# A change to a kernel

A Trainium2 kernel in raw Bass. Each change is traced through the code before it is run; then its result is given, and at the end why.

## The inputs

The reference program's inputs, by name, type and shape:

~~~text
x: float32 [64, 32, 256]
ctx_1024: float32 [64, 257, 256]
L0_xattn_Wk: float32 [256, 256]
L0_xattn_Wv: float32 [256, 256]
L0_xattn_bv: float32 [256]
L0_xattn_Wq: float32 [256, 256]
L0_xattn_bq: float32 [256]
L0_xattn_Wo: float32 [256, 256]
L0_xattn_bo: float32 [256]
L0_attn_w_qkv: float32 [256, 3072]
L0_attn_w_gate: float32 [256, 1024]
L0_attn_w_out: float32 [1024, 256]
L0_ffn_gate_w: float32 [8, 256]
L0_ffn_w1: float32 [8, 1024, 256]
L0_ffn_w2: float32 [8, 256, 1024]
L0_ffn_w3: float32 [8, 1024, 256]
~~~

## The kernel

This version passes the check below. Parts that the changes do not touch are left out, as marked.

~~~python
from contextlib import ExitStack
import numpy as np
import concourse.bass as bass
from concourse import mybir
F32 = mybir.dt.float32
F32R = mybir.dt.float32r
I32 = mybir.dt.int32
U32 = mybir.dt.uint32
ALU = mybir.AluOpType
ACT = mybir.ActivationFunctionType
AX = mybir.AxisListType
P = 128
B, T, D = 64, 32, 256
S = 257
DC = D // P
BT = P // T
NT = B // BT
# ... lines 18 to 21 left out
E, HID = 8, 1024
HC = HID // P
TOP = 2
SLOT_TILES = (TOP * NT * P + E * (P - 1)) // P
SLOTS = SLOT_TILES * P
TW = SLOT_TILES + SLOT_TILES % 2
MAXT = NT
# ... lines 29 to 32 left out
C_TWOS = C_MASK + T
C_LOW = C_TWOS + P
C_ONES = C_LOW + P
C_BATCH = C_ONES + P
C_IOTA = C_BATCH + BT
C_STEP = C_IOTA + E
C_TILE = C_STEP + MAXT
C_I128 = C_TILE + TW
C_ID1 = C_I128 + P
# ... lines 42 to 44 left out
C_END = C_ID2 + TOP * NT
def constants():
# ... lines 47 to 51 left out
    c[:, C_LOW:C_LOW + P] = p[:, None] < p[None, :]
    c[:, C_ONES:C_ONES + P] = 1.0
    c[:, C_BATCH:C_BATCH + BT] = p[:, None] // T == np.arange(BT)[None, :]
    c[:, C_IOTA:C_IOTA + E] = np.arange(E)
    c[:, C_STEP:C_STEP + MAXT] = P * np.arange(MAXT)
    c[:, C_TILE:C_TILE + TW] = np.arange(TW)
    c[:, C_I128:C_I128 + P] = p[None, :]
# ... lines 59 to 61 left out
    c[:, C_ID2:C_ID2 + TOP * NT] = p[:, None] + P * (np.arange(TOP * NT)[None, :] // TOP) + 1
    return c
def wait(eng, sem, value):
    if isinstance(value, int) and value <= 0:
        return
    eng.wait_ge(sem, value)
# ... lines 68 to 80 left out
def build(nc, ctx, a, out):
    BASE = 16512
    TOP_ADDR = 229344
    EXP_BYTES = 2 * DC * HID * 4
    W13_AT = TOP_ADDR - E * EXP_BYTES
    EARLY = 2
    LATE_AT = W13_AT + EARLY * EXP_BYTES
    slab = ctx.enter_context(nc.sbuf_tensor("slab", [P, (TOP_ADDR - BASE) // 4], F32))
    at = {"low": BASE, "late": LATE_AT}
    def place(name, shape, dtype=F32, where="low"):
        n = 4
        for d in shape[1:]:
            n *= d
        t = nc.alloc_sbuf_tensor_at(name, shape, dtype, offset=at[where])
        at[where] += (n + 31) // 32 * 32
        return t
    con = place("con", [P, C_END])
# ... lines 98 to 103 left out
    tile_e = place("tile_e", [P, SLOT_TILES], I32)
    slot_row = place("slot_row", [P, SLOT_TILES], I32)
    slot_w = place("slot_w", [P, SLOT_TILES])
    experts_at = at["low"]
    x_all = place("x_all", [P, NT, D])
    gw = place("gw", [P, DC, E])
    W_OUT_AT = at["low"]
    w_out_hi = nc.alloc_sbuf_tensor_at("w_out_hi", [P, FC, D], F32R, offset=at["low"])
    w_out = place("w_out", [P, FC, D])
    shared = at["low"]
    w13 = nc.alloc_sbuf_tensor_at("w13", [P, E, 2, DC, HID], F32, offset=W13_AT)
    ident = con[:, C_ID:C_ID + P]
    ones = con[:, C_ONES:C_ONES + P]
    wa_hi = nc.alloc_sbuf_tensor_at("wa_hi", [P, DC, 4 * HF], F32R, offset=TOP_ADDR - 2 * DC * 4 * HF * 4)
    wa_lo = nc.alloc_sbuf_tensor_at("wa_lo", [P, DC, 4 * HF], F32R, offset=TOP_ADDR - DC * 4 * HF * 4)
    SW = 512
    NPIECE = DC * 4 * HF // SW
    assert NPIECE == NT
# ... lines 122 to 127 left out
    ctx_n1 = nc.alloc_sbuf_tensor_at("ctx_n1", [P, BT, KC, D], F32, offset=W13_AT)
# ... lines 129 to 140 left out
    bias = place("bias", [P, D])
# ... lines 142 to 155 left out
    assert at["low"] <= W13_AT and at["late"] <= TOP_ADDR - 2 * DC * 4 * HF * 4, (at, W13_AT)
    at["low"], at["late"] = shared, LATE_AT
# ... lines 158 to 163 left out
    assert at["late"] <= TOP_ADDR - 2 * DC * 4 * HF * 4
    in_slot = nc.alloc_sbuf_tensor_at("in_slot", [P, NT * TOP, P], F32R, offset=at["low"])
    qT = place("qT", [P, FC, 2 * P])
    kT = place("kT", [P, FC, 2 * P])
    in_tile = nc.alloc_sbuf_tensor_at("in_tile", [P, NT * TOP, TW], F32, offset=at["low"])
    cmp2_at = at["low"] + 4 * NT * TOP * TW
    v_sb = place("v_sb", [P, 2, HF])
    what_id = nc.alloc_sbuf_tensor_at("what_id", [P, NT * TOP, TW], F32R, offset=at["low"])
    what_w = nc.alloc_sbuf_tensor_at("what_w", [P, NT * TOP, 2, TW], F32R, offset=at["low"] + 4 * NT * TOP * TW)
    gol_at = at["low"]
# ... lines 174 to 179 stand in the diff
    xn2 = place("xn2", [P, 2, D])
    XN_T = NT - 2 * 2
    xn3_first = nc.alloc_sbuf_tensor_at("xn3_first", [P, XN_T, D], F32, offset=W13_AT)
    xn3_last = nc.alloc_sbuf_tensor_at("xn3_last", [P, NT - XN_T, D], F32, offset=gol_at)
    def xn3(t):
        return xn3_first[:, t, :] if t < XN_T else xn3_last[:, t - XN_T, :]
# ... lines 186 to 192 stand in the diff
    sq3 = place("sq3", [P, 2])
    rstd3 = place("rstd3", [P, 2])
    sc = place("sc", [P, NT, E])
    m8 = place("m8", [P, NT, 8])
    i8 = place("i8", [P, NT, 8], U32)
    pick = place("pick", [P, NT * TOP])
    chosen = place("chosen", [P, NT * TOP, E])
    both = place("both", [P, NT, E])
    tiles = [place(f"tiles{i}", [P, 4 + E]) for i in range(2)]
    rank = place("rank", [P, NT * TOP])
    lead = place("lead", [P, NT * TOP])
    inf = place("inf", [P, NT * TOP])
    tilef = place("tilef", [P, NT * TOP])
    dv = place("dv", [P, NT])
    spare = place("spare", [P, SLOT_TILES])
    assert at["low"] <= W13_AT, (at, W13_AT)
    at["low"] = cmp2_at
    e1 = place("e1", [P, NT])
    e1p = place("e1p", [P, NT])
    top_w = place("top_w", [P, NT, TOP])
# ... lines 213 to 219 stand in the diff
    pos_in = place("pos_in", [P, NT * TOP], I32)
    tef = place("tef", [P, SLOT_TILES])
    assert at["low"] <= cmp2_at + 4 * (2 * HF - NT * TOP * TW)
    at["low"] = experts_at
    w_hi = place("w_hi", [P, 6, PC], F32R)
    w_lo = place("w_lo", [P, 6, PC], F32R)
    xs_sb = place("xs_sb", [P, D])
    xh = place("xh", [P, DC, P], F32R)
    xl = place("xl", [P, DC, P], F32R)
    h_sb = place("h_sb", [P, HID])
    hh = place("hh", [P, HC, P], F32R)
    hl = place("hl", [P, HC, P], F32R)
    w2_sb = place("w2_sb", [P, HC, D])
    y_sb = place("y_sb", [P, D])
    assert at["low"] <= W13_AT, (at, W13_AT)
    ps = ctx.enter_context(nc.psum_tensor("ps", [P, 8, 512], F32))
    xn_d = nc.dram_tensor("xn_d", ((NT + 1) * P, D), F32, kind="Internal").ap()
    def sem(name):
        return ctx.enter_context(nc.semaphore(name))
    l_con, l_wqk, l_wx, l_wo, l_z = (sem(n) for n in ("l_con", "l_wqk", "l_wx", "l_wo", "l_z"))
    XQ = 4
    FIRST_LN = (slice(0, NT // XQ), slice(NT // XQ, NT))
    LN2_T = NT - BT
    SECOND_LN = (slice(0, LN2_T), slice(LN2_T, NT))
    l_x = [sem(f"l_x{q}") for q in range(XQ)]
    l_stage = [sem("l_stage0"), sem("l_stage1")]
    l_ctxT = [sem("l_ctxT0"), sem("l_ctxT1")]
    l_ctxN = [sem(f"l_ctxN{i}") for i in range(NBUF)]
    l_w13 = sem("l_w13")
    s_st, s_var, s_part, s_sqrt, s_rstd, s_bvb, s_mm, s_ev, s_zero, s_split_hi, s_split_lo = (
        sem(n) for n in ("s_st", "s_var", "s_part", "s_sqrt", "s_rstd", "s_bvb", "s_mm", "s_ev", "s_zero", "s_split_hi", "s_split_lo"))
    (x_ln, x_tr, x_xnT, x_qk, x_qkT, x_sc, x_max, x_nmax, x_exp, x_plast, x_pt, x_pT, x_pv, x_norm, x_ct, x_cT,
     x_out, x_bias, x_x1, x_bn) = (sem("x_" + n) for n in (
         "ln", "tr", "xnT", "qk", "qkT", "sc", "max", "nmax", "exp", "plast", "pt", "pT", "pv", "norm", "ct", "cT",
         "out", "bias", "x1", "bn"))
    (a_ln, a_tr, a_hi, a_lo, a_qk, a_neg, a_e, a_qku, a_gt, a_gtu, a_v, a_vu, a_sc, a_att, a_den, a_de, a_rec, a_norm,
     a_num, a_o, a_y, a_x2, a_bn) = (sem("a_" + n) for n in (
         "ln", "tr", "hi", "lo", "qk", "neg", "e", "qk_used", "gate", "gate_used", "v", "v_used", "sc", "att", "den",
         "de", "rec", "norm", "num", "o", "y", "x2", "bn"))
    a_gh, a_gl, a_wh, a_wl, a_wr = (sem("a_" + n) for n in ("gate_hi", "gate_lo", "w_out_hi", "w_out_lo", "w_out_round"))
    (g_part, g_var, g_sq, g_rs, g_ln, g_tr, g_xT, g_mm, g_sc, g_max, g_idx, g_keep) = (sem("g_" + n) for n in (
# ... lines 261 to 267 stand in the diff
         "xs", "xtr", "xh", "xl", "up", "dn", "uhi", "ulo", "dhi", "dlo", "silu", "h", "t", "hh", "hl",
         "y", "st"))
    f_w2 = [sem("f_w2a"), sem("f_w2b")]
    block = ctx.enter_context(nc.Block())
    @block.sync
    def _(sp):
        def weight(buf, name, done):
            sp.dma_start(buf[:, :, :], a[name].rearrange("(c p) n -> p c n", p=P)).then_inc(done, 16)
        def load_x(q):
            ts = slice(q * NT // XQ, (q + 1) * NT // XQ)
            sp.dma_start(x_all[:, ts, :], a["x"][:, ts, :]).then_inc(l_x[q], 16)
# ... lines 279 to 284 left out
        sp.dma_start(con[:, :], a["con"]).then_inc(l_con, 16)
# ... lines 286 to 314 left out
        for e in range(E // 2, E):
# ... lines 316 to 323 left out
        def load_w2(t):
            e = sp.value_load(tile_e[0:1, bass.ds(t, 1)], min_val=0, max_val=E - 1)
# ... lines 326 to 336 left out
    def _(pool):
# ... lines 338 to 344 left out
        with pool.Fori(0, NT // 2) as i:
            for p in range(2):
# ... lines 347 to 349 left out
                pool.tensor_tensor(row, row, bias[:, :], ALU.add).then_inc(x_bias, 1)
# ... lines 351 to 353 left out
                pool.tensor_tensor(lo_all[:, bass.ds(t * SW, SW)], stage[:, p, :],
                                   hi_all[:, bass.ds(t * SW, SW)].bitcast(F32), ALU.subtract).then_inc(s_split_lo, 1)
        for r in range(NT // 2):
            rows = slice(2 * r * P, (2 * r + 2) * P)
# ... lines 358 to 360 left out
            pool.dma_start(xn_d[rows, :].rearrange("(t p) d -> p t d", p=P), xn3_round(r)).then_inc(
                g_keep if 2 * r < XN_T else g_keep2, 16)
        def gather(t):
            if not valid(t, SLOT_TILES):
                return
            wait(pool, f_xtr, t)
            pool.indirect_dma_start(xs_sb[:, :], None, xn_d, bass.IndirectOffsetOnAxis(slot_row[:, t:t + 1], 0)).then_inc(f_xs, 16)
# ... lines 368 to 373 stand in the diff
            if not valid(t, SLOT_TILES):
                return
            pool.wait_ge(f_y, t + 1)
            wait(pool, f_st, 16 * t)
            pool.indirect_dma_start(out, bass.IndirectOffsetOnAxis(slot_row[:, t:t + 1], 0), y_sb[:, :], None,
                                    compute_op=ALU.add).then_inc(f_st, 16)
        gather(0)
# ... lines 381 to 385 left out
    def _(pe):
# ... lines 387 to 411 left out
        pe.matmul(ps[:, 3, 0:D], ones[0:1, :], bor[0:1, :], start=False, stop=True).then_inc(s_mm, 1)
# ... lines 413 to 499 left out
        def across(bank, f):
            for half in range(2):
                cols = slice(f + half * P, f + (half + 1) * P)
                for dc in range(DC):
                    m = mm3(ps[:, bank, half * 2 * P:(half + 1) * 2 * P], wa_hi[:, dc, cols], wa_lo[:, dc, cols],
                            xT_hi[:, dc, :], xT_lo[:, dc, :], dc == 0, dc == DC - 1)
            return m
        def a_qks(r, ns):
            for n in ns:
# ... lines 509 to 513 left out
        def a_gates(r, ns=range(4)):
            for n in ns:
# ... lines 516 to 528 left out
        def a_scores(r, s):
            wait(pe, a_qku, 8 * r + 8)
            wait(pe, a_o, 8 * r)
            for c in range(FC):
                for b in range(BT):
                    tok = slice(s * P + b * T, s * P + (b + 1) * T)
                    for h in range(2):
                        rows = slice(h * HD, (h + 1) * HD)
# ... lines 537 to 541 left out
        def a_dens(r):
            wait(pe, a_att, 2 * r + 2)
            for s in range(2):
                pe.matmul(ps[:, 4 + s, :], con[:, C_TWOS:C_TWOS + P], att[:, s, :, :, :].rearrange("p c h t -> p (c h t)"),
                          start=True, stop=True).then_inc(a_den, 1)
        def a_nums(r, s):
            wait(pe, a_norm, 2 * r + s + 1)
            wait(pe, a_x2, r)
            wait(pe, a_vu, 4 * r + 4)
            wait(pe, a_o, 8 * r + 4 * s)
            for c in range(FC):
                for h in range(2):
                    for b in range(BT):
                        rows = slice(b * T, (b + 1) * T)
                        m = pe.matmul(ps[h * HD:(h + 1) * HD, 4 + b, (s * FC + c) * T:(s * FC + c + 1) * T],
                                      v_sb[rows, s, (2 * c + h) * HD:(2 * c + h + 1) * HD], att[rows, s, c, h, :],
                                      start=True, stop=True, tile_position=(b * T, h * HD))
            m.then_inc(a_num, 1)
        def a_proj(r, u, s):
            wait(pe, a_o, 8 * r + 8)
            wait(pe, a_gl, 4 * r + 2 * s + 2)
            wait(pe, a_wr, 4)
            rows = slice(s * P, (s + 1) * P)
            for c in range(FC):
                m = mm3(ps[:, 6, s * D:(s + 1) * D], goh[:, c, rows], gol[:, u, c, rows], w_out_hi[:, c, :], w_out_lo[:, c, :],
                        c == 0, c == FC - 1)
            if s == 1:
                m.then_inc(a_y, 1)
        def astep(r, u):
# ... lines 571 to 577 left out
            for s in range(2):
                if before:
                    a_nums(r - 1, s)
# ... lines 581 to 587 left out
            for s in range(2):
                if before:
                    a_proj(r - 1, 1 - u, s)
                a_scores(r, s)
        def g_trs(r):
            wait(pe, g_ln, 2 * r + 2)
            wait(pe, a_gtu, 2 * NT)
            wait(pe, g_xT, r - 1)
            for dc in range(DC):
                for s in range(2):
                    m = pe.transpose(ps[:, r % 2, dc * 2 * P + s * P:dc * 2 * P + (s + 1) * P],
                                     xn3(2 * r + s)[:, dc * P:(dc + 1) * P], ident)
            m.then_inc(g_tr, 1)
        def g_logits(r):
            wait(pe, g_xT, r + 1)
            bank = 2 if 2 * r < LATE_T else 3
            for s in range(2):
                t = 2 * r + s
                for dc in range(DC):
# ... lines 607 to 644 stand in the diff
        pe.wait_ge(l_wo, 32)
        wait(pe, a_lo, 1)
        a_qks(0, range(0, 2))
        xstep(NT, 0)
        a_qks(0, range(2, 4))
        xstep(NT + 1, 1)
        a_qks(0, range(4, 6))
# ... lines 652 to 660 stand in the diff
                m = pe.matmul(ps[:, 6, 0:TW], in_slot[:, n, :], what_id[:, n, :], start=n == 0, stop=n == TOP * NT - 1)
        m.then_inc(r_rows, 1)
        for q in range(TOP * NT // 4):
            if q % 4 == 0:
                pe.wait_ge(r_what, 2 * (q // 4 + 1))
            for n in range(4 * q, 4 * q + 4):
                m = pe.matmul(ps[:, 7, 0:2 * TW], in_slot[:, n, :], what_w[:, n, :, :].rearrange("p k t -> p (k t)"),
                              start=n == 0, stop=n == TOP * NT - 1)
        m.then_inc(r_tab, 1)
        def xtr(t):
# ... lines 671 to 674 left out
            for dc in range(DC):
                m = pe.transpose(ps[:, 6, dc * P:(dc + 1) * P], xs_sb[:, dc * P:(dc + 1) * P], ident)
            m.then_inc(f_xtr, 1)
        def up(t):
# ... lines 679 to 681 left out
            for c in range(4):
                wait(pe, f_silu if c % 2 == 0 else f_h, 2 * t - 1 + c // 2)
                wait(pe, f_ulo, 4 * t + c + 1)
                for dc in range(DC):
                    cols = slice(dc * 512, (dc + 1) * 512)
                    m = mm3(ps[:, c, :], xh[:, dc, :], xl[:, dc, :], w_hi[:, c, cols], w_lo[:, c, cols],
                            dc == 0, dc == DC - 1)
                m.then_inc(f_up, 1)
        def down(t):
# ... lines 691 to 694 left out
            for c in range(HC):
# ... lines 696 to 698 left out
                cols = slice(c % (HC // 2) * D, (c % (HC // 2) + 1) * D)
                m = mm3(ps[:, 7, 0:D], hh[:, c, :], hl[:, c, :], w_hi[:, 4 + half_, cols], w_lo[:, 4 + half_, cols],
# ... lines 701 to 724 left out
    def _(act):
        def deviation(n, ts, k):
            act.wait_ge(s_var, k + 1)
            act.activation(rstd[n][:, ts], rstd[n][:, ts], ACT.Sqrt, bias=eps[:, 0:1]).then_inc(s_sqrt, 1)
# ... lines 729 to 736 left out
        act.activation(bias[:, :], ps[:, 3, 0:D], ACT.Copy).then_inc(s_ev, 3)
# ... lines 738 to 743 left out
        def qk_ev(t, p):
# ... lines 745 to 748 left out
            for dc in range(DC):
                m = act.activation(qkT[:, p, dc, :], ps[:, 3, dc * P:(dc + 1) * P], ACT.Identity, bias=c_qk[:, dc:dc + 1])
            m.then_inc(x_qkT, 1)
        def exp(t, p):
# ... lines 753 to 756 left out
            act.activation(prob[:, p, 0:S], ps[:, p, 0:S], ACT.Exp, bias=nmx[:, p, :], scale=D ** -0.5,
# ... lines 758 to 791 left out
        def elu_parts(r, ns):
            for n in ns:
                wait(act, a_qk, 8 * r + n + 1)
                wait(act, a_e, 8 * r + n - 1)
                act.activation(neg[:, n % 2, :], ps[:, n % 4, :], ACT.Relu, scale=-1.0).then_inc(a_neg, 1)
                wait(act, a_neg, 8 * r + n + 1)
                wait(act, a_qku, 8 * r + n - 1)
                act.activation(ex[:, n % 2, :], neg[:, n % 2, :], ACT.Exp, scale=-1.0).then_inc(a_e, 1)
# ... lines 800 to 808 left out
        def gated_hi(r, u, s):
            wait(act, a_o, 8 * r + 4 * s + 4)
            wait(act, a_y, r)
            rows = slice(s * P, (s + 1) * P)
            for k in range(2):
                cs = slice(4 * k, 4 * k + 4)
                act.activation(goh[:, cs, rows], goT[:, u, cs, rows], ACT.Copy).then_inc(a_gh, 1)
        def den_ev(r):
            for s in range(2):
                wait(act, a_den, 2 * r + s + 1)
                act.activation(den[:, s, :], ps[:, 4 + s, :], ACT.Identity, bias=con[:, C_EPS2:C_EPS2 + 1]).then_inc(a_de, 1)
        def gates(r, u, ns=range(4)):
            for n in ns:
                wait(act, a_gt, 4 * r + n + 1)
                wait(act, a_y, r - 1)
                act.activation(goT[:, u, 2 * n:2 * n + 2, :].rearrange("p c n -> p (c n)"), ps[:, n, :], ACT.Tanh,
                               scale=0.5).then_inc(a_gtu, 1)
# ... lines 826 to 830 left out
        def g_sqrt(r):
            if not valid(r, NR):
                return
            wait(act, g_var, r + 1)
            act.activation(rstd3[:, :], rstd3[:, :], ACT.Sqrt, bias=eps[:, 0:1]).then_inc(g_sq, 1)
        def g_xT_ev(r):
            wait(act, g_tr, r + 1)
            wait(act, g_mm, r - 1)
            act.activation(xT3[:, r % 2, :, :], ps[:, r % 2, :].rearrange("p (c d) -> p c d", c=DC), ACT.Copy).then_inc(g_xT, 1)
        def astep(r, u):
# ... lines 841 to 849 left out
                values(r, s)
            if r == NR - 1:
                gates(r, u, range(3, 4))
            a_hi_ev(r + 1)
            if r == 0:
                deviation(1, SECOND_LN[1], len(FIRST_LN) + 1)
                w_out_round()
# ... lines 857 to 871 stand in the diff
        xstep(NT, 0)
        elu_parts(0, range(2, 6))
        for r in range(NR):
            astep(r, r % 2)
# ... lines 876 to 881 stand in the diff
            for c in cs:
                wait(act, f_up, 4 * (t - 1) + c + 1)
                act.activation(w_hi[:, c, :].rearrange("p (c n) -> p c n", c=DC),
                               w13[:, bass.ds(e, 1), c % 2, :, c // 2 * 512:(c // 2 + 1) * 512].rearrange("p a c n -> p (a c) n"),
                               ACT.Copy).then_inc(f_uhi, 1)
        def down_hi(t):
            if not valid(t, SLOT_TILES):
# ... lines 889 to 906 left out
        def y_ev(t):
# ... lines 908 to 911 left out
            act.activation(y_sb[:, :], ps[:, 7, 0:D], ACT.Identity, scale=slot_w[:, bass.ds(t, 1)]).then_inc(f_y, 1)
# ... lines 913 to 917 left out
        def expert(t):
            return act.value_load(tile_e[0:1, bass.ds(t, 1)], min_val=0, max_val=E - 1) if valid(t, SLOT_TILES) else None
# ... lines 920 to 931 left out
        act.wait_ge(r_map, 1)
        act.wait_ge(l_w13, 16 * E)
# ... lines 934 to 942 left out
    def _(dve):
# ... lines 944 to 948 left out
        def variance(n, ts, done):
            k = groups[0]
            groups[0] += 1
            even, odd = (lambda m: bn6[n][:, ts, m]), (lambda m: bn6[n][:, ts, 3 + m])
            mean_, rstd_, half_, sq_ = mean[n][:, ts], rstd[n][:, ts], half[:, ts], sq[:, ts]
            dve.wait_ge(done, ts.stop)
            dve.tensor_tensor(mean_, even(1), odd(1), ALU.add).then_inc(s_part, 1)
            dve.tensor_tensor(half_, even(1), odd(1), ALU.subtract).then_inc(s_part, 1)
            dve.tensor_tensor(rstd_, even(2), odd(2), ALU.add).then_inc(s_part, 1)
            dve.wait_ge(s_part, 7 * k + 3)
            dve.tensor_scalar(mean_, mean_, 0.5, None, ALU.mult).then_inc(s_part, 1)
            dve.tensor_scalar(half_, half_, 0.5, None, ALU.mult).then_inc(s_part, 1)
            dve.wait_ge(s_part, 7 * k + 5)
            dve.tensor_tensor(sq_, half_, half_, ALU.mult).then_inc(s_part, 1)
            dve.tensor_scalar(rstd_, rstd_, 1.0 / D, None, ALU.mult).then_inc(s_part, 1)
            dve.wait_ge(s_part, 7 * k + 7)
            dve.tensor_tensor(rstd_, rstd_, sq_, ALU.add).then_inc(s_var, 1)
        def inverse(n, ts, k):
            dve.wait_ge(s_sqrt, k + 1)
            dve.reciprocal(rstd[n][:, ts], rstd[n][:, ts]).then_inc(s_rstd, 1)
            dve.wait_ge(s_rstd, k + 1)
        def normed(dst, t, n, done):
            dve.tensor_scalar(dst, row(t), mean[n][:, bass.ds(t, 1)], rstd[n][:, bass.ds(t, 1)],
                              ALU.subtract, ALU.mult).then_inc(done, 1)
# ... lines 973 to 982 left out
        for ec in range(DC):
            dve.tensor_scalar(bvb[:, ec, :], ones, bvc[:, ec:ec + 1], None, ALU.mult).then_inc(s_bvb, 1)
# ... lines 985 to 989 left out
        def maxes(t, p):
# ... lines 991 to 993 left out
            dve.reduce_max(mx[:, p, :], ps[:, p, 0:S], AX.X).then_inc(x_max, 1)
            dve.wait_ge(x_max, t + 1)
            dve.tensor_scalar(nmx[:, p, :], mx[:, p, :], -(D ** -0.5), None, ALU.mult).then_inc(x_nmax, 1)
        def last_row(t, p):
# ... lines 998 to 1000 left out
            dve.reciprocal(rrs[:, p, :], rs[:, p, :])
            dve.tensor_scalar(p_last[:, p, :], con[:, C_BATCH:C_BATCH + BT], prob[:, p, S - 1:S], None,
                              ALU.mult).then_inc(x_plast, 1)
        def norm(t, p):
# ... lines 1005 to 1009 left out
            dve.tensor_scalar(cn[:, :], ps[:, 5, 0:D], rrs[:, p, :], None, ALU.mult).then_inc(x_norm, 1)
        def x1(t, p):
# ... lines 1012 to 1015 left out
            dve.tensor_tensor(row(t), ps[:, 7, 0:D], row(t), ALU.add).then_inc(x_x1, 1)
# ... lines 1017 to 1047 left out
        def a_lo_ev(r):
# ... lines 1049 to 1051 left out
            dve.tensor_tensor(xT_lo[:, :, :], ps[:, 7 if r else 2, :].rearrange("p (c d) -> p c d", c=DC), xT_hi[:, :, :].bitcast(F32),
                              ALU.subtract).then_inc(a_lo, 1)
        def masks(r):
            mask = con[:, C_MASK:C_MASK + T].rearrange("p (a b t) -> p a b t", a=1, b=1).to_broadcast([P, 2, FC, T])
            wait(dve, a_sc, r + 1)
            for h in range(2):
                dve.tensor_tensor(att[:, :, :, h, :], ps[:, 4 + h, :].rearrange("p (s c t) -> p s c t", s=2, c=FC), mask,
                                  ALU.mult).then_inc(a_att, 1)
        def elu(r, n):
# ... lines 1061 to 1065 left out
            dve.scalar_tensor_tensor(dst[:, n // 2 * 2:n // 2 * 2 + 2, :].rearrange("p c n -> p (c n)"), ps[:, n % 4, :], 0.0,
                                     ex[:, n % 2, :], ALU.max, ALU.add).then_inc(a_qku, 1)
        def recip(r, k):
            if not valid(r, NR):
                return
            s, half_ = k // 2, slice(k % 2 * 256, (k % 2 + 1) * 256)
            wait(dve, a_de, 2 * r + s + 1)
            dve.reciprocal(den[:, s, half_], den[:, s, half_]).then_inc(a_rec, 1)
        def norm_att(r, s):
            wait(dve, a_rec, 4 * r + 2 * s + 2)
            a = att[:, s, :, :, :].rearrange("p c h t -> p (c h t)")
            dve.tensor_tensor(a, a, den[:, s, :], ALU.mult).then_inc(a_norm, 1)
        def gated(r, u, s):
            wait(dve, a_num, 2 * r + s + 1)
            for b in range(BT):
                g = goT[:, u, :, s * P + b * T:s * P + (b + 1) * T]
                num = ps[:, 4 + b, s * FC * T:(s + 1) * FC * T].rearrange("p (c t) -> p c t", t=T)
                dve.scalar_tensor_tensor(g, g, 1.0, num, ALU.add, ALU.mult).then_inc(a_o, 1)
        def pair(t, n):
            return t[:, 2 * n:2 * n + 2, :].rearrange("p c n -> p (c n)")
        def gated_lo(r, u, s):
            rows = slice(s * P, (s + 1) * P)
            for k in range(2):
                cs = slice(4 * k, 4 * k + 4)
                wait(dve, a_gh, 4 * r + 2 * s + k + 1)
                dve.tensor_tensor(gol[:, u, cs, rows], goT[:, u, cs, rows], goh[:, cs, rows].bitcast(F32),
                                  ALU.subtract).then_inc(a_gl, 1)
        def w_out_lows():
            for n in range(4):
                dve.wait_ge(a_wh, n + 1)
                dve.tensor_tensor(pair(w_out_lo, n), pair(w_out, n), pair(goh, n).bitcast(F32),
                                  ALU.subtract).then_inc(a_wl, 1)
        def x2(r):
            rows = x_all[:, bass.ds(2 * r, 2), :].rearrange("p a d -> p (a d)")
            wait(dve, a_y, r + 1)
            dve.tensor_tensor(rows, ps[:, 6, :], rows, ALU.add).then_inc(a_x2, 1)
        def g_stats(r):
            if not valid(r, NR):
                return
            rows = bn6[2][:, 2 * r:2 * r + 2, :]
            wait(dve, a_x2, r + 1)
            for s in range(2):
                stats_of(2 * r + s, 2, a_bn)
            wait(dve, a_bn, 2 * r + 2)
            wait(dve, g_ln, 2 * r)
            dve.tensor_tensor(mean3[:, :], rows[:, :, 1], rows[:, :, 4], ALU.add).then_inc(g_part, 1)
            dve.tensor_tensor(dif3[:, :], rows[:, :, 1], rows[:, :, 4], ALU.subtract).then_inc(g_part, 1)
            dve.tensor_tensor(sum3[:, :], rows[:, :, 2], rows[:, :, 5], ALU.add).then_inc(g_part, 1)
            wait(dve, g_part, 5 * r + 3)
            dve.scalar_tensor_tensor(sq3[:, :], dif3[:, :], 0.25, dif3[:, :], ALU.mult, ALU.mult).then_inc(g_part, 1)
            wait(dve, g_part, 5 * r + 4)
            dve.scalar_tensor_tensor(rstd3[:, :], sum3[:, :], 1.0 / D, sq3[:, :], ALU.mult, ALU.add).then_inc(g_var, 1)
            dve.tensor_scalar(mean3[:, :], mean3[:, :], 0.5, None, ALU.mult).then_inc(g_part, 1)
        def g_lns(r):
# ... lines 1120 to 1122 left out
            dve.reciprocal(rstd3[:, :], rstd3[:, :]).then_inc(g_rs, 1)
            wait(dve, g_part, 5 * r + 5)
            wait(dve, g_rs, r + 1)
            for s in range(2):
                dve.tensor_scalar(xn3(2 * r + s), x_all[:, 2 * r + s, :], mean3[:, s:s + 1], rstd3[:, s:s + 1],
                                  ALU.subtract, ALU.mult).then_inc(g_ln, 1)
        def astep(r, u):
# ... lines 1130 to 1150 left out
            if before:
                for s in range(2):
                    gated(r - 1, 1 - u, s)
                    gated_lo(r - 1, 1 - u, s)
# ... lines 1155 to 1159 left out
            g_stats(r - 2)
# ... lines 1161 to 1165 left out
        steps = [0]
        def link(m):
            steps[0] += 1
            m.then_inc(r_step, 1)
            dve.wait_ge(r_step, steps[0])
        def top_two(part):
            ts = slice(0, LATE_T) if part == 0 else slice(LATE_T, NT)
            n = ts.stop - ts.start
            ns = slice(ts.start * TOP, ts.stop * TOP)
            wait(dve, g_mm, ts.stop // 2)
            dve.tensor_copy(sc[:, ts, :].rearrange("p t e -> p (t e)"), ps[:, 2 + part, ts.start * E:ts.stop * E]).then_inc(g_sc, 1)
            wait(dve, g_sc, part + 1)
            for t in range(ts.start, ts.stop):
                dve.max(m8[:, t, :], sc[:, t, :]).then_inc(g_max, 1)
            wait(dve, g_max, ts.stop)
            for t in range(ts.start, ts.stop):
                dve.max_index(i8[:, t, :], m8[:, t, :], sc[:, t, :]).then_inc(g_idx, 1)
            wait(dve, g_idx, ts.stop)
            link(dve.tensor_copy(pick[:, ns].rearrange("p (t k) -> p t k", k=TOP), i8[:, ts, 0:TOP]))
            link(dve.tensor_tensor(chosen[:, ns, :], pick[:, ns].rearrange("p (n a) -> p n a", a=1).to_broadcast([P, n * TOP, E]),
                                   con[:, C_IOTA:C_IOTA + E].rearrange("p (a e) -> p a e", a=1).to_broadcast([P, n * TOP, E]),
# ... lines 1187 to 1210 stand in the diff
                                  con[:, C_I128:C_I128 + P].rearrange("p (a s) -> p a s", a=1).to_broadcast([P, 4, P]),
                                  inf[:, 4 * q:4 * q + 4].rearrange("p (n a) -> p n a", a=1).to_broadcast([P, 4, P]),
                                  ALU.is_equal).then_inc(r_in, 1)
        def counts():
            for b in scan:
                link(dve.memset(b[:, 0:8, :], 0.0))
            link(dve.tensor_copy(scan[0][:, 8:8 + LATE_T, :], both[:, 0:LATE_T, :]))
            cur = 0
            for d in (1, 2, 4, 8):
                link(dve.tensor_tensor(scan[1 - cur][:, 8:8 + LATE_T, :], scan[cur][:, 8:8 + LATE_T, :],
# ... lines 1221 to 1228 stand in the diff
            recip(r, 0)
# ... lines 1230 to 1251 stand in the diff
        xstep(NT - 1, 1)
        elu(0, 0)
        elu(0, 1)
        xstep(NT, 0)
        elu(0, 2)
        elu(0, 3)
        xstep(NT + 1, 1)
# ... lines 1259 to 1264 left out
        def up_lo(t, cs, e):
            if not valid(t, SLOT_TILES):
                return
            for c in cs:
                wait(dve, f_uhi, 4 * t + c + 1)
                dve.tensor_tensor(w_lo[:, c, :].rearrange("p (c n) -> p c n", c=DC),
                                  w13[:, bass.ds(e, 1), c % 2, :, c // 2 * 512:(c // 2 + 1) * 512].rearrange("p a c n -> p (a c) n"),
# ... lines 1272 to 1288 stand in the diff
        cur = 0
        for d in (1, 2, 4):
            link(dve.tensor_tensor(tiles[1 - cur][:, 4:], tiles[cur][:, 4:], tiles[cur][:, 4 - d:4 - d + E], ALU.add))
            cur = 1 - cur
        end = tiles[cur]
        link(dve.tensor_tensor(prod[:, :, :], chosen[:, :, :],
# ... lines 1295 to 1304 stand in the diff
        for h in range(2):
            n = TOP * NT // 2
            ns = slice(h * n, (h + 1) * n)
# ... lines 1308 to 1328 stand in the diff
        dve.wait_ge(r_w, 1)
        dve.wait_ge(r_done, 1)
        up_lo(0, range(2), expert(0))
        def down_lo(t):
            if not valid(t, SLOT_TILES):
                return
            for c in range(2):
                wait(dve, f_dhi, 2 * t + c + 1)
                src = w2_sb[:, c * HC // 2:(c + 1) * HC // 2, :].rearrange("p c d -> p (c d)")
                dve.tensor_tensor(w_lo[:, 4 + c, :], src, w_hi[:, 4 + c, :].bitcast(F32), ALU.subtract).then_inc(f_dlo, 1)
        def times(t, j):
# ... lines 1340 to 1343 left out
            cols = slice(j * 512, (j + 1) * 512)
            dve.tensor_tensor(h_sb[:, cols], h_sb[:, cols], ps[:, 2 * j + 1, :], ALU.mult).then_inc(f_h, 1)
        def x_lo(t):
# ... lines 1347 to 1349 left out
            dve.tensor_tensor(xl[:, :, :], ps[:, 6, 0:D].rearrange("p (c d) -> p c d", c=DC), xh[:, :, :].bitcast(F32),
                              ALU.subtract).then_inc(f_xl, 1)
        def h_lo(t):
# ... lines 1353 to 1355 left out
            dve.tensor_tensor(hl[:, :, :], ps[:, 4:6, :].rearrange("p a (c d) -> p (a c) d", c=4), hh[:, :, :].bitcast(F32),
                              ALU.subtract).then_inc(f_hl, 1)
# ... lines 1358 to 1375 left out
def kernel(x, ctx_1024, L0_xattn_Wk, L0_xattn_Wv, L0_xattn_bv, L0_xattn_Wq, L0_xattn_bq, L0_xattn_Wo, L0_xattn_bo,
# ... lines 1377 to 1381 left out
    arrays = {
        "con": constants(),
# ... lines 1384 to 1395 left out
        "w13": np.stack([w1, w3], axis=1).reshape(E, 2, HID, DC, P).transpose(0, 4, 1, 3, 2).reshape(E, P, 2 * DC * HID),
        "w2": w2.reshape(E, D, HC, P).transpose(0, 3, 2, 1).reshape(E, P, HC * D),
# ... lines 1398 to 1408 left out
~~~

## The check

Each version is built for the chip and then run in the instruction-level simulator with its race detector on. The run must end, and the outputs must be finite and agree with the reference within bounds. A version can fail by a data race, a semaphore race, a deadlock, NaN or inf, wrong values, a read of memory that it has not written, or a refusal by the build. The simulator fills memory that was never written with NaN and refuses most reads of bytes that still belong to an earlier tile. The race detector takes semaphore waits and drains, with what follows from them, as order. Queue order serves between TensorE's matmuls and transposes, except in the row-tile case below; on another engine it does not order a compute instruction's write after an earlier compute instruction's read, whatever the distance. It also counts as data races, when nothing orders them, two engines on one PSUM bank and 32-partition quadrant, reads included; two matmuls from different row tiles of one tiling mode into one bank and quadrant; and two Pool instructions in which different Q7 cores both read or both write the same 16 partitions, the cores being counted from each operand's start partition. A wait on an engine's compute instruction covers its earlier compute instructions. Most reads of SBUF or PSUM bytes last written under another tensor's name are refused, padding included.

## Change 1, to the kernel above

~~~diff
--- before.py
+++ after.py
@@ -174,6 +174,8 @@
     gol = nc.alloc_sbuf_tensor_at("gol", [P, 2, FC, 2 * P], F32R, offset=at["low"])
     goT = place("goT", [P, 2, FC, 2 * P])
     xT3 = nc.alloc_sbuf_tensor_at("xT3", [P, 2, DC, 2 * P], F32, offset=at["low"])
+    apart_at = at["low"]
+    apart = nc.alloc_sbuf_tensor_at("apart", [P, 2, 4, P], F32, offset=at["low"])
     xT_hi = place("xT_hi", [P, DC, 2 * P], F32R)
     xT_lo = place("xT_lo", [P, DC, 2 * P], F32R)
     scan = [nc.alloc_sbuf_tensor_at(f"scan{i}", [P, NT + 8, E], F32, offset=at["low"] + i * 4 * (NT + 8) * E) for i in range(2)]
@@ -186,7 +188,8 @@
     def xn3_round(r):
         return xn3_first[:, 2 * r:2 * r + 2, :] if 2 * r < XN_T else xn3_last[:, 2 * r - XN_T:2 * r - XN_T + 2, :]
     PC = 1024
-    LATE_T = NT - 2
+    LATE_T = NT - 4
+    ACT_Q = 4
     mean3 = place("mean3", [P, 2])
     dif3 = place("dif3", [P, 2])
     sum3 = place("sum3", [P, 2])
@@ -213,7 +216,7 @@
     w_h = place("w_h", [P, NT * TOP], F32R)
     w_l = place("w_l", [P, NT * TOP], F32R)
     cmp = place("cmp", [P, E, MAXT])
-    cmp2 = nc.alloc_sbuf_tensor_at("cmp2", [P, SLOT_TILES, E], F32, offset=cmp2_at - 4 * NT * TOP * TW)
+    cmp2 = nc.alloc_sbuf_tensor_at("cmp2", [P, SLOT_TILES, E], F32, offset=apart_at)
     prod = place("prod", [P, NT * TOP, E])
     pos = place("pos", [P, NT * TOP], I32)
     pos_tile = place("pos_tile", [P, NT * TOP], I32)
@@ -261,7 +264,7 @@
         "part", "var", "sq", "rs", "ln", "tr", "xT", "mm", "sc", "max", "idx", "keep"))
     r_step, r_d, r_e1, r_both, r_rank, r_id, r_what, r_in, r_rows, r_tab, r_map, r_done, r_w = (
         sem("r_" + n) for n in ("step", "d", "e1", "both", "rank", "id", "what", "in", "rows", "tab", "map", "done", "w"))
-    g_keep2, r_inf = sem("g_keep2"), sem("r_inf")
+    g_keep2, r_inf, r_apart, r_ain = sem("g_keep2"), sem("r_inf"), sem("r_apart"), sem("r_in_act")
     o_init = sem("o_init")
     (f_xs, f_xtr, f_xh, f_xl, f_up, f_dn, f_uhi, f_ulo, f_dhi, f_dlo, f_silu, f_h, f_t, f_hh, f_hl, f_y,
      f_st) = (sem("f_" + n) for n in (
@@ -368,6 +371,7 @@
         pool.wait_ge(l_z, 32)
         pool.wait_ge(o_init, 16 * NT // 2)
         pool.wait_ge(r_done, 1)
+        pool.wait_ge(r_what, 4)
         pool.wait_ge(g_keep, 16 * XN_T // 2)
         pool.wait_ge(g_keep2, 16 * (NT - XN_T) // 2)
         def scatter(t):
@@ -607,38 +611,36 @@
                     m = pe.matmul(ps[:, bank, t * E:(t + 1) * E], xT3[:, r % 2, dc, s * P:(s + 1) * P], gw[:, dc, :],
                                   start=dc == 0, stop=dc == DC - 1)
             m.then_inc(g_mm, 1)
-        def g_ranks(part):
-            wait(pe, r_both, part + 1)
-            ts = slice(0, LATE_T) if part == 0 else slice(LATE_T, NT)
-            cols = slice(ts.start * E, ts.stop * E)
-            pe.matmul(ps[:, part, cols], con[:, C_LOW:C_LOW + P], both[:, ts, :].rearrange("p t e -> p (t e)"), start=True, stop=False)
-            m = pe.matmul(ps[:, part, cols], ones, scan[0][:, 7 + ts.start:7 + ts.stop, :].rearrange("p t e -> p (t e)"),
-                          start=False, stop=True)
-            if part == 1:
-                m = pe.matmul(ps[:, 3, 0:E], ones, scan[0][:, 7 + NT, :], start=True, stop=True)
-            m.then_inc(r_rank, 1)
+        def ranks():
+            pe.wait_ge(r_both, 1)
+            pe.matmul(ps[:, 0, 0:NT * E], con[:, C_LOW:C_LOW + P], both[:, :, :].rearrange("p t e -> p (t e)"), start=True, stop=False)
+            pe.matmul(ps[:, 0, 0:NT * E], ones, scan[0][:, 7:7 + NT, :].rearrange("p t e -> p (t e)"), start=False, stop=True)
+            pe.matmul(ps[:, 1, 0:E], ones, scan[0][:, 7 + NT, :], start=True, stop=True).then_inc(r_rank, 1)
         def drain(r, u):
             a_proj(r - 1, 1 - u, 0)
             a_dens(r)
             a_proj(r - 1, 1 - u, 1)
             g_trs(0)
             g_trs(1)
-            for k in range(3):
-                g_logits(k)
-                g_trs(k + 2)
+            g_logits(0)
             a_nums(r, 0)
+            g_trs(2)
+            g_logits(1)
+            g_trs(3)
+            g_logits(2)
+            a_nums(r, 1)
+            g_trs(4)
             g_logits(3)
             g_trs(5)
             g_logits(4)
+            a_proj(r, u, 0)
             g_logits(5)
-            a_nums(r, 1)
+            a_proj(r, u, 1)
             g_trs(6)
             g_logits(6)
-            for s in range(2):
-                a_proj(r, u, s)
             g_trs(7)
-            g_ranks(0)
             g_logits(7)
+            ranks()
         a_trs(0)
         xstep(NT - 1, 1)
         pe.wait_ge(s_split_lo, NPIECE)
@@ -652,9 +654,11 @@
         for r in range(NR):
             astep(r, r % 2)
         drain(NR - 1, (NR - 1) % 2)
-        g_ranks(1)
         for q in range(TOP * NT // 4):
-            pe.wait_ge(r_in, q + 1)
+            if q < TOP * NT // 4 - ACT_Q:
+                pe.wait_ge(r_in, q + 1)
+            else:
+                pe.wait_ge(r_ain, q - (TOP * NT // 4 - ACT_Q) + 1)
             if q % 4 == 0:
                 pe.wait_ge(r_id, q // 4 + 1)
             for n in range(4 * q, 4 * q + 4):
@@ -857,15 +861,26 @@
             g_sqrt(r - 2)
         def drain(r, u):
             den_ev(r)
-            for k in range(3):
-                g_xT_ev(k)
-            g_sqrt(r - 1)
-            for k in range(3, 7):
+            for k in range(4):
                 g_xT_ev(k)
             gated_hi(r, u, 0)
+            g_xT_ev(4)
+            g_sqrt(r - 1)
+            g_xT_ev(5)
             gated_hi(r, u, 1)
+            g_xT_ev(6)
             g_sqrt(r)
             g_xT_ev(7)
+        def in_slots(qs):
+            for k, q in enumerate(qs):
+                wait(act, r_ain, k - 1)
+                for j in range(4):
+                    m = act.activation(apart[:, k % 2, j, :], con[:, C_I128:C_I128 + P], ACT.Abs, scale=-1.0,
+                                       bias=inf[:, 4 * q + j:4 * q + j + 1])
+                m.then_inc(r_apart, 1)
+                act.wait_ge(r_apart, k + 1)
+                act.activation(in_slot[:, 4 * q:4 * q + 4, :].rearrange("p n s -> p (n s)"),
+                               apart[:, k % 2, :, :].rearrange("p n s -> p (n s)"), ACT.Relu, scale=-1.0, bias=ones[:, 0:1]).then_inc(r_ain, 1)
         a_hi_ev(0)
         xstep(NT - 1, 1)
         elu_parts(0, range(0, 2))
@@ -876,6 +891,8 @@
         drain(NR - 1, (NR - 1) % 2)
         act.wait_ge(r_d, 1)
         act.activation(e1[:, :], dv[:, :], ACT.Exp).then_inc(r_e1, 1)
+        act.wait_ge(r_inf, 1)
+        in_slots(range(TOP * NT // 4 - ACT_Q, TOP * NT // 4))
         def up_hi(t, cs, e):
             if not valid(t, SLOT_TILES):
                 return
@@ -1187,24 +1204,21 @@
                                    ALU.is_equal))
             by_k = chosen[:, ns, :].rearrange("p (t k) e -> p t k e", k=TOP)
             link(dve.tensor_tensor(both[:, ts, :], by_k[:, :, 0, :], by_k[:, :, 1, :], ALU.add))
-        def places(part):
-            ts = slice(0, LATE_T) if part == 0 else slice(LATE_T, NT)
-            ns = slice(ts.start * TOP, ts.stop * TOP)
-            wait(dve, r_rank, part + 1)
-            seen = ps[:, part, ts.start * E:ts.stop * E].rearrange("p (t e) -> p t e", e=E)
-            by_k = lambda b: b[:, ns, :].rearrange("p (t k) e -> p t k e", k=TOP)
+        def places():
+            dve.wait_ge(r_rank, 1)
+            seen = ps[:, 0, 0:NT * E].rearrange("p (t e) -> p t e", e=E)
+            by_k = lambda b: b[:, :, :].rearrange("p (t k) e -> p t k e", k=TOP)
             for k in range(TOP):
                 link(dve.tensor_tensor(by_k(prod)[:, :, k, :], by_k(chosen)[:, :, k, :], seen, ALU.mult))
-            link(dve.reduce_sum(rank[:, ns], prod[:, ns, :], AX.X))
-            link(dve.tensor_copy(pos[:, ns], rank[:, ns]))
-            dve.tensor_scalar(pos_in[:, ns], pos[:, ns], P - 1, None, ALU.bitwise_and).then_inc(r_step, 1)
-            dve.tensor_scalar(pos_tile[:, ns], pos[:, ns], P.bit_length() - 1, None, ALU.logical_shift_right).then_inc(r_step, 1)
+            link(dve.reduce_sum(rank[:, :], prod[:, :, :], AX.X))
+            link(dve.tensor_copy(pos[:, :], rank[:, :]))
+            dve.tensor_scalar(pos_in[:, :], pos[:, :], P - 1, None, ALU.bitwise_and).then_inc(r_step, 1)
+            dve.tensor_scalar(pos_tile[:, :], pos[:, :], P.bit_length() - 1, None, ALU.logical_shift_right).then_inc(r_step, 1)
             steps[0] += 2
             dve.wait_ge(r_step, steps[0])
-            dve.tensor_copy(inf[:, ns], pos_in[:, ns]).then_inc(r_step, 1)
-            dve.tensor_copy(lead[:, ns], pos_tile[:, ns]).then_inc(r_step, 1)
-            steps[0] += 2
-            dve.wait_ge(r_step, steps[0])
+            dve.tensor_copy(inf[:, :], pos_in[:, :]).then_inc(r_inf, 1)
+            link(dve.tensor_copy(lead[:, :], pos_tile[:, :]))
+            dve.wait_ge(r_inf, 1)
         def in_slots(qs):
             for q in qs:
                 dve.tensor_tensor(in_slot[:, 4 * q:4 * q + 4, :],
@@ -1221,8 +1235,8 @@
                                        scan[cur][:, 8 - d:8 - d + LATE_T, :], ALU.add))
                 cur = 1 - cur
             assert cur == 0
-            link(dve.tensor_copy(scan[0][:, 7, :], scan[1][:, 7, :]))
-            dve.memset(scan[1][:, 0:1, :], 0.0).then_inc(r_both, 1)
+            for b in tiles:
+                link(dve.memset(b[:, 0:4], 0.0))
         def drain(r, u):
             masks(r)
             g_lns(r - 2)
@@ -1230,22 +1244,20 @@
             recip(r, 1)
             x2(r - 1)
             norm_att(r, 0)
-            g_stats(r - 1)
             recip(r, 2)
             recip(r, 3)
             norm_att(r, 1)
+            gated(r, u, 0)
+            g_stats(r - 1)
+            gated(r, u, 1)
+            gated_lo(r, u, 0)
+            gated_lo(r, u, 1)
             g_lns(r - 1)
-            for s in range(2):
-                gated(r, u, s)
-            for s in range(2):
-                gated_lo(r, u, s)
             top_two(0)
             x2(r)
             g_stats(r)
             g_lns(r)
             counts()
-            places(0)
-            in_slots(range(0, 1))
         dve.wait_ge(l_z, 32)
         a_lns(0)
         a_lo_ev(0)
@@ -1272,17 +1284,21 @@
                                   w_hi[:, c, :].bitcast(F32).rearrange("p (c n) -> p c n", c=DC), ALU.subtract).then_inc(f_ulo, 1)
         def expert(t):
             return dve.value_load(tile_e[0:1, bass.ds(t, 1)], min_val=0, max_val=E - 1) if valid(t, SLOT_TILES) else None
-        in_slots(range(1, 4))
         top_two(1)
-        link(dve.tensor_tensor(scan[0][:, 8 + LATE_T, :], scan[0][:, 7 + LATE_T, :], both[:, LATE_T, :], ALU.add))
-        dve.tensor_tensor(scan[0][:, 9 + LATE_T, :], scan[0][:, 8 + LATE_T, :], both[:, LATE_T + 1, :], ALU.add).then_inc(r_both, 1)
+        for t in range(LATE_T, NT - 1):
+            link(dve.tensor_tensor(scan[0][:, 8 + t, :], scan[0][:, 7 + t, :], both[:, t, :], ALU.add))
+        dve.tensor_tensor(scan[0][:, 7 + NT, :], scan[0][:, 6 + NT, :], both[:, NT - 1, :], ALU.add).then_inc(r_both, 1)
         dve.tensor_tensor(dv[:, :], m8[:, :, 1], m8[:, :, 0], ALU.subtract).then_inc(r_d, 1)
-        in_slots(range(4, 2 * LATE_T // 4))
-        for b in tiles:
-            link(dve.memset(b[:, 0:4], 0.0))
-        places(1)
-        in_slots(range(2 * LATE_T // 4, TOP * NT // 4))
-        link(dve.tensor_tensor(cmp[:, :, :], ps[:, 3, 0:E].rearrange("p (e a) -> p e a", a=1).to_broadcast([P, E, MAXT]),
+        dve.wait_ge(r_e1, 1)
+        link(dve.tensor_scalar(e1p[:, :], e1[:, :], 1.0, None, ALU.add))
+        link(dve.reciprocal(top_w[:, :, 0], e1p[:, :]))
+        link(dve.tensor_tensor(top_w[:, :, 1], e1[:, :], top_w[:, :, 0], ALU.mult))
+        flat = top_w[:, :, :].rearrange("p t k -> p (t k)")
+        link(dve.tensor_copy(w_h[:, :], flat))
+        link(dve.tensor_tensor(w_l[:, :], flat, w_h[:, :].bitcast(F32), ALU.subtract))
+        places()
+        in_slots(range(TOP * NT // 4 - ACT_Q))
+        link(dve.tensor_tensor(cmp[:, :, :], ps[:, 1, 0:E].rearrange("p (e a) -> p e a", a=1).to_broadcast([P, E, MAXT]),
                                con[:, C_STEP:C_STEP + MAXT].rearrange("p (a m) -> p a m", a=1).to_broadcast([P, E, MAXT]),
                                ALU.is_gt))
         link(dve.reduce_sum(tiles[0][:, 4:], cmp[:, :, :], AX.X))
@@ -1295,10 +1311,6 @@
                                end[:, 3:3 + E].rearrange("p (a e) -> p a e", a=1).to_broadcast([P, TOP * NT, E]), ALU.mult))
         link(dve.reduce_sum(rank[:, :], prod[:, :, :], AX.X))
         link(dve.tensor_tensor(tilef[:, :], rank[:, :], lead[:, :], ALU.add))
-        link(dve.tensor_tensor(cmp2[:, :, :], con[:, C_TILE:C_TILE + SLOT_TILES].rearrange("p (t a) -> p t a", a=1).to_broadcast([P, SLOT_TILES, E]),
-                               end[:, 4:].rearrange("p (a e) -> p a e", a=1).to_broadcast([P, SLOT_TILES, E]), ALU.is_ge))
-        link(dve.reduce_sum(tef[:, :], cmp2[:, :, :], AX.X))
-        dve.tensor_scalar(tile_e[:, :], tef[:, :], float(E - 1), None, ALU.min).then_inc(r_map, 1)
         def over_tiles(v, n):
             return v.rearrange("p (n a) -> p n a", a=1).to_broadcast([P, n, TW])
         dve.wait_ge(g_keep2, 16 * (NT - XN_T) // 2)
@@ -1308,21 +1320,20 @@
             link(dve.tensor_tensor(in_tile[:, ns, :], con[:, C_TILE:C_TILE + TW].rearrange("p (a t) -> p a t", a=1).to_broadcast([P, n, TW]),
                                    over_tiles(tilef[:, ns], n), ALU.is_equal))
             dve.tensor_tensor(what_id[:, ns, :], in_tile[:, ns, :], over_tiles(con[:, C_ID2 + h * n:C_ID2 + (h + 1) * n], n), ALU.mult).then_inc(r_id, 1)
-        dve.wait_ge(r_e1, 1)
-        link(dve.tensor_scalar(e1p[:, :], e1[:, :], 1.0, None, ALU.add))
-        link(dve.reciprocal(top_w[:, :, 0], e1p[:, :]))
-        link(dve.tensor_tensor(top_w[:, :, 1], e1[:, :], top_w[:, :, 0], ALU.mult))
-        flat = top_w[:, :, :].rearrange("p t k -> p (t k)")
-        link(dve.tensor_copy(w_h[:, :], flat))
-        link(dve.tensor_tensor(w_l[:, :], flat, w_h[:, :].bitcast(F32), ALU.subtract))
-        for h in range(2):
+        link(dve.tensor_tensor(cmp2[:, :, :], con[:, C_TILE:C_TILE + SLOT_TILES].rearrange("p (t a) -> p t a", a=1).to_broadcast([P, SLOT_TILES, E]),
+                               end[:, 4:].rearrange("p (a e) -> p a e", a=1).to_broadcast([P, SLOT_TILES, E]), ALU.is_ge))
+        link(dve.reduce_sum(tef[:, :], cmp2[:, :, :], AX.X))
+        dve.tensor_scalar(tile_e[:, :], tef[:, :], float(E - 1), None, ALU.min).then_inc(r_map, 1)
+        def weight_rows(h):
             n = TOP * NT // 2
             ns = slice(h * n, (h + 1) * n)
             dve.tensor_tensor(what_w[:, ns, 0, :], in_tile[:, ns, :], over_tiles(w_h[:, ns].bitcast(F32), n), ALU.mult).then_inc(r_what, 1)
             dve.tensor_tensor(what_w[:, ns, 1, :], in_tile[:, ns, :], over_tiles(w_l[:, ns].bitcast(F32), n), ALU.mult).then_inc(r_what, 1)
+        weight_rows(0)
         dve.wait_ge(r_rows, 1)
         link(dve.tensor_scalar(spare[:, :], ps[:, 6, 0:SLOT_TILES], 0.0, con[:, C_SPARE1:C_SPARE1 + 1], ALU.is_equal, ALU.mult))
         dve.scalar_tensor_tensor(slot_row[:, :], ps[:, 6, 0:SLOT_TILES], -1.0, spare[:, :], ALU.add, ALU.add).then_inc(r_done, 1)
+        weight_rows(1)
         dve.wait_ge(r_tab, 1)
         link(dve.tensor_copy(slot_w[:, :], ps[:, 7, 0:SLOT_TILES]))
         dve.tensor_tensor(slot_w[:, :], slot_w[:, :], ps[:, 7, TW:TW + SLOT_TILES], ALU.add).then_inc(r_w, 1)
~~~

### Trace

1. Hunks in order.
- `apart`, [P,2,4,P], is placed at the offset shared by `xT3` and `xT_hi`.
- `LATE_T` goes from 14 to 12, and `ACT_Q` = 4 is new.
- `cmp2` moves from the `in_tile` bytes to `apart_at`.
- Semaphores `r_apart` and `r_ain` are new.
- Pool gains a wait on `r_what` at 4.
- On PE, one `ranks()` replaces two `g_ranks`. It writes banks 0 and 1, and `drain` is reordered. The in_slot loop waits on `r_in` for q 0-3 and on `r_ain` for q 4-7.
- On ACT, `drain` is reordered and a new `in_slots` builds q 4-7 through `apart`.
- On DVE, `places` runs once and signals `r_inf`. `counts` loses its `r_both`. `drain` is reordered. The weights come before `places`, `cmp2` comes after `what_id`, and `what_w` is split by `weight_rows`.

2. Sizes. BT = 4, NT = 16, SLOT_TILES = (4096+1016)//128 = 39, TW = 40. `apart` is 2*4*128*4 = 4096 bytes. `xT3` is 2*2*256*4 = 4096, and `xT_hi` plus `xT_lo` is 2048+2048. All three cover one range, and `scan` starts after it. `cmp2` is 39*8*4 = 1248 bytes, so it covers `apart[:,0,0]`, `apart[:,0,1]` and part of `apart[:,0,2]`. No cursor moves, so the space does not grow.

3. Does the reordered drain (r=7, u=1) hang? PE runs logits 0, which needs `g_xT_ev(0)`; ACT does evacuations 0-3 first. `a_nums(7,0)` needs `a_norm` 15 and `a_x2` 7, and DVE's `x2(6)` and `norm_att` precede `gated`. Transposes 2 and 3 need `g_ln` 6 and 8, while `g_lns(5)` has brought it to 12. `a_nums(7,1)` needs `a_o` 60 from `gated(0)`, which only needs `a_num` 15. ACT's `gated_hi(0)` needs the same 60. Evacuation 4 needs `g_trs(4)`, which follows `a_nums(1)`. `g_sqrt(6)` needs `g_stats(6)`, placed between the two `gated` calls. Evacuation 5 needs `g_trs(5)`, after logits 3. `gated_hi(1)` then frees `gated_lo(1)` and `g_lns(6)`, so `g_ln` is 14 for `g_trs(6)`. `a_proj(7)` for s=0 needs `a_gl` 30, for s=1 32, both reachable. `x2(7)`, `g_stats(7)`, `g_sqrt(7)` and `g_lns(7)` then lead to `g_trs(7)`. No cycle appears.

4. PSUM in the drain. `a_nums` writes banks 4-7. For s=1 it waits for `a_o` 60, after DVE has read the first half; `gated(1)` waits for `a_num` 16. `a_proj(7,·,0)` into bank 6 waits for `a_o` 64. Logits 0-5 go to bank 2, and 6 and 7 go to bank 3, because 12 < 12 is false. `top_two(0)` reads bank 2 after `g_mm` 6, and PE then writes only bank 3 for logits. `ranks` writes banks 0 and 1 behind logits 7, whose wait is `g_xT` 8, so ACT's reads have ended.

5. Do `g_lns(6)` writes to `xn3_last` damage live gating data? They cover 4096 bytes at `gol_at`, in the u=0 half. Its last reader is `a_proj(6,0,·)`, queued on PE ahead of `a_nums(7,0)`, and `gated(7,1,0)` has already waited for that through `a_num` 15. Ordered.

6. Values of the ranks. `counts` zeroes rows 0-7 of both scans and scans 12 rows with shifts 1,2,4,8, ending in `scan[0]`. The dropped copy of row 7 moved a zero. The late loop fills rows 20, 21 and 22 with t=12,13,14, then row 23 = row 22 + `both[15]`. PE reads rows 7-22 as exclusive prefixes and row 23 as the total, after `r_both` 1. Bank 0 gets 128 columns and bank 1 gets 8. `tiles[...][0:4]` is cleared before the scan over tiles. Correct.

7. ACT's new construction: `Abs` with scale -1 and bias `inf` gives |inf-s|, and `Relu` with scale -1 and bias 1 gives exactly 1 where equal, otherwise 0 for integers. `inf` is written before `r_inf` 1, and `in_slot` writes for q 4-7 are disjoint from DVE's q 0-3. Reuse of an `apart` half at k=2 waits for `r_ain` 1, at k=3 for 2. The first `apart` write follows `r_inf`, which follows `r_rank`, which follows all PE reads of `xT3`. The earlier side of `apart` is closed.

8. Later side of `apart`: who orders the `cmp2` write behind ACT's use? ACT, for k=2 (q=6), writes `apart[:, 0, j, :]` and reads `apart[:, k % 2, :, :]` in the Relu that increments `r_ain` to 3. DVE after `inc(r_inf, 1)` runs: `link(lead)`, `wait_ge(r_inf, 1)`, its own `in_slots(range(4))`, the `cmp` link, the tile scan, `prod`, `rank`, `tilef`, `wait_ge(g_keep2, ...)`, then twice `in_tile` and `what_id`, then `link(dve.tensor_tensor(cmp2...` .
 - `link` waits concern `r_step`, incremented only by DVE.
 - `g_keep2` comes from Pool's DMAs of `xn3_last`, which depend on `g_ln` and not on ACT's slots.
 - `r_e1` was waited before `places`, and ACT's `in_slots` follows that increment.
 - `r_ain` is waited only by ACT and PE. PE reaches DVE by `r_rows`, whose wait is printed after both `cmp2` instructions.

 So nothing orders ACT's k=0 and k=2 writes and reads of `apart[:,0]` against DVE's 1248-byte write. `reduce_sum` of `cmp2` is equally exposed to ACT's k=2 writes. In the earlier version `cmp2` shared bytes only with DVE-side `in_tile`, so this pairing is new.

9. Could time hide it? ACT has four rounds of four 128-element activations plus one of 512; DVE has four 512-element compares, several short linked steps and four 640-element products. The streams are comparable in length, and the detector asks for semaphore order, not spacing. An overlap might also show as a read of bytes last written under the other name, but that depends on timing.

10. Rest. `what_w` second half precedes `r_tab`, and PE waits `r_what` 4 at q=4. DVE's wait for `r_rows` comes after `weight_rows(0)`; PE's `r_rows` needs only `r_id`, `r_in` and `r_ain`, so there is no cycle. Pool's `r_what` 4 is reached after `r_done` without Pool. The `e1` and `top_w` bytes lie in old `v_sb`, whose PE readers precede `g_mm` 8.

11. Weighing. Drain order, banks and arithmetic hold. The `cmp2` write over `apart` without any path from `r_ain` is certain on every schedule. A refused read under another name is only possible. The forecast is a data race between ACT on `apart` and DVE on `cmp2`.

Verdict before the run: it fails with a data race (chance of passing: 4 in 100).

### Result

The version failed with a data race.

~~~text
RaceCondition: Single-core race (core 0)
WRITE(cmp2_152) without proper synchronization with prior op READ(apart_119) which is Activation instruction #408, but this WRITE is only synchronized with Activation instructions through #393.
Prior Instruction I-7221 : ACT Activation wait:S[r_apart]>=3 out=[dt.float32r@in_slot_109_set+3072:[[4096, 128], [1, 512]]] in=[dt.float32@apart_119_set:[[1024, 128], [1, 512]], dt.float32@con_49_set+416:[[790, 128], [1, 1]], -1, 0] func=ActivationFunctionType.Relu  update:S[r_in_act]++1
Current Instruction I-8677 : DVE TensorTensor out=[dt.float32@cmp2_152_set:[[312, 128], [1, 312]]] in=[dt.float32@con_49_set+572:[[790, 128], [1, 39], [0, 8]], dt.float32@tiles1_139_set+4:[[12, 128], [0, 39], [1, 8]]] op=AluOpType.is_ge  update:S[r_step]++1
  F
~~~

## Trying a fix

Step 8 found this fault. I-7221, ACT's `Relu` behind `r_apart` 3, is its k=2 read of `apart[:,0]`; I-8677 is DVE's 39 by 8 `cmp2` write, covered only through Activation #393. DVE must wait on `r_ain` before it; `cmp2`'s old bytes hold live `in_tile`.

~~~diff
--- before.py
+++ after.py
@@ -1321,4 +1321,5 @@
                                    over_tiles(tilef[:, ns], n), ALU.is_equal))
             dve.tensor_tensor(what_id[:, ns, :], in_tile[:, ns, :], over_tiles(con[:, C_ID2 + h * n:C_ID2 + (h + 1) * n], n), ALU.mult).then_inc(r_id, 1)
+        dve.wait_ge(r_ain, ACT_Q)
         link(dve.tensor_tensor(cmp2[:, :, :], con[:, C_TILE:C_TILE + SLOT_TILES].rearrange("p (t a) -> p t a", a=1).to_broadcast([P, SLOT_TILES, E]),
                                end[:, 4:].rearrange("p (a e) -> p a e", a=1).to_broadcast([P, SLOT_TILES, E]), ALU.is_ge))
~~~

Each of ACT's four `Relu` instructions raises `r_ain` once, so 4 covers every access to `apart` before `cmp2` is written. ACT needs only `r_inf` and its own counts, both available before DVE stops, so no cycle arises. No bytes move. The main risk is a second race hidden by the first, most likely around the later `weight_rows(1)` and left-out waits before the expert buffers are loaded; the computed ranges make that small. Chance of passing: 86 in 100.

The patched version passed the check.

The run confirms that `dve.wait_ge(r_ain, ACT_Q)` ends the race and that nothing hidden behind it fails; the patched version was not run on a chip. The fault is cured, with slightly more order than needed: `cmp2` touches half 0 only, so a count of 3 suffices, and the k=3 round can no longer overlap the write. "DVE must wait" is too strong: bytes that, by the printed lines, DVE alone uses at that stage and is done with, the 1536 bytes of `sc`, `m8` and `i8`, should also do.

## Why change 1 failed

The rule is the check's: between two engines, semaphore waits and drains, with what follows from them, give order. The Trainium skill's architecture overview also calls unsynchronised access to one memory by two engines a real hazard. A chip could thus be harmed: DVE could overwrite `apart` before the Relu, or ACT could overwrite `cmp2` before `reduce_sum`. Before the change DVE built every slot, no `apart` existed, and `cmp2` lay on the bytes of `in_tile`.

The trace in hindsight. The forecast before the first run was right, and step 8 decided it.

Step 8 errs in "shared bytes only with DVE-side `in_tile`": `v_sb` is placed at the same offset as `in_tile`, so those bytes were also `v_sb`'s, which PE reads.

Step 5 errs in "They cover 4096 bytes": `g_lns(6)` writes tiles 12 and 13, 2048 bytes. All of `xn3_last`, with `g_lns(7)`, is 4096. Its order argument stands.

Step 9 errs in "four 640-element products": two of those four instructions are the `is_equal` compares that write `in_tile`, and only the two that write `what_id` are products. The sizes stand.

The result settles step 9's doubt as to which failure is met: the race, not a refused read.

To carry over. When a change gives another engine a new scratch tensor and lays a later tensor over it, look for a wait by the later writer that covers, directly or through other waits, the last use of the bytes they share; a handshake that reaches it only after its write does not count.
